# A change to a kernel

A Trainium2 kernel in raw Bass. Each change is traced through the code before it is run; then its result is given, and at the end why.

## The inputs

From the reference program:

~~~python
kernel_name = 'mk_gnn_preln_d4_gnn_r32_cd8cd6'
~~~

The reference program's inputs, by name, type and shape:

~~~text
x: float32 [3125, 128]
src: int32 [100000]
dst: int32 [100000]
edge_attr_16: float32 [100000, 16]
edge_attr_3: float32 [100000, 3]
L0_gnn_W_msg1: float32 [259, 128]
L0_gnn_b_msg1: float32 [128]
L0_gnn_W_msg2: float32 [128, 128]
L0_gnn_b_msg2: float32 [128]
L0_gnn_W_gate: float32 [256, 128]
L0_gnn_b_gate: float32 [128]
L0_gnn_W_upd1: float32 [256, 128]
L0_gnn_b_upd1: float32 [128]
L0_gnn_W_upd2: float32 [128, 128]
L0_gnn_b_upd2: float32 [128]
L0_gnn_ln_gamma: float32 [128]
L0_gnn_ln_beta: float32 [128]
L1_gnn_Ws: float32 [5, 128, 128]
L1_gnn_bs: float32 [5, 128]
L1_gnn_ews: float32 [5, 128, 16]
L1_gnn_ebs: float32 [5, 128]
L2_gnn_W1: float32 [128, 256]
L2_gnn_a1_src: float32 [256]
L2_gnn_a1_dst: float32 [256]
L2_gnn_b1: float32 [256]
L2_gnn_W2: float32 [256, 128]
L2_gnn_a2_src: float32 [128]
L2_gnn_a2_dst: float32 [128]
L2_gnn_b2: float32 [128]
L3_gnn_W: float32 [128, 128]
L3_gnn_att: float32 [4, 64]
~~~

## The kernel

This version passes the check below. Parts that the changes do not touch are left out, as marked.

~~~python
import concourse.bass as bass
from concourse import mybir
from contextlib import ExitStack
N, D, E = 3125, 128, 100000
P = 125
NT = N // P
EP = 128
ET = 4
CE = EP * ET
NC = 196
TILES = NC * ET
WD = 25
NW = N // WD
STEPS = NC + NW - 1
HP = NC // 2
FAR = 2048
KEYS = NT * WD
HOT = KEYS + 1
HALF_N = N // 2
AW = 1 + 16
# ... lines 21 to 24 left out
MW = AW + D
# ... lines 26 to 36 left out
RMAX = bass.bass_isa.ReduceOp.max
class Serial:
    def __init__(self, eng, sem, base=0):
        self.eng, self.sem, self.base, self.n = eng, sem, base, 0
    def __call__(self, ins):
        self.n += 1
        ins.then_inc(self.sem, 1)
        self.eng.wait_ge(self.sem, self.base + self.n)
# ... lines 45 to 48 left out
def prepare(nc, t, a, keep):
    with ExitStack() as ctx:
        sb = lambda n, s, d: ctx.enter_context(nc.sbuf_tensor("A_" + n, s, d))
        pb = lambda n, s, d: ctx.enter_context(nc.psum_tensor("A_" + n, s, d))
        sem = lambda n: ctx.enter_context(nc.semaphore("A_" + n))
        two = lambda n, s, d: [sb(f"{n}{u}", s, d) for u in range(2)]
# ... lines 55 to 62 left out
        hT = two("hT", [D, 4 * P], F32)
        w, b1 = sb("w", [D, 2 * D], F32), sb("b1", [P, D], F32)
        wc, wp = sb("wc", [3, D], F32), sb("wp", [3, 3, D], BF16)
        p_out, q_f = two("p_out", [P, 4, D], F32), sb("q_f", [P, 4, D], F32)
        q_part = [two(f"q_part{m}_", [P, 4, D], BF16) for m in range(3)]
# ... lines 68 to 73 left out
        step_id, left = sb("step_id", [EP, STEPS], F32), sb("left", [HP, 2, STEPS], F16)
# ... lines 75 to 79 left out
        (wloads, wc_in, feat_in, src_in, dst_in, last_in, iotas, chain, var_ready, std_ready, shift_ready, h_ready, hT_ps, hT_ready, pq_ps,
         p_ready, q_based, q_hi, q_rest, q_mid, q_ready, left_ready, cnt_ready, row_ready, row_stored, leave_ready, leave_stored,
         stored, tabled, zeroed, feat_hi, feat_rest, feat_mid, feat_lo, feat_stored, wp_ready, pad_stored) = (sem(n) for n in (
            "wloads", "wc_in", "feat_in", "src_in", "dst_in", "last_in", "iotas", "chain", "var_ready", "std_ready", "shift_ready",
            "h_ready", "hT_ps", "hT_ready", "pq_ps", "p_ready", "q_based", "q_hi", "q_rest", "q_mid", "q_ready", "left_ready", "cnt_ready",
            "row_ready", "row_stored", "leave_ready", "leave_stored", "stored", "tabled", "zeroed", "feat_hi", "feat_rest", "feat_mid",
            "feat_lo", "feat_stored", "wp_ready", "pad_stored"))
        x_in = [sem(f"x_in{u}") for u in range(B)]
        pq_stored = [sem(f"pq_stored{u}") for u in range(2)]
        h_stored = [sem(f"h_stored{u}") for u in range(B)]
# ... lines 90 to 94 left out
        def _(sp):
# ... lines 96 to 104 left out
            for g in range(G):
# ... lines 106 to 108 left out
                sp.wait_ge(p_ready, g + 1)
# ... lines 110 to 115 left out
            for m in range(3):
                sp.dma_start(t["Q"][m, N:N + 3 * WD, :], q_part[m][(G - 1) % 2][0:3 * WD, 0, :]).then_inc(pad_stored, 16)
# ... lines 118 to 125 left out
        def _(pool):
            i = nc.gpsimd.iota
            kw = dict(allow_small_or_imprecise_dtypes=True)
            i(edges_of[:, :], pattern=[[WD, NW - 1]], base=WD, channel_multiplier=0, **kw).then_inc(iotas, 1)
            i(step_id[:, :], pattern=[[1, STEPS]], base=0, channel_multiplier=0, **kw).then_inc(iotas, 1)
# ... lines 131 to 133 left out
            i(keep["iota_d"][:, :], pattern=[[1, WD]], base=0, channel_multiplier=0, **kw).then_inc(iotas, 1)
# ... lines 135 to 138 left out
        def _(act):
# ... lines 140 to 147 left out
            def feature(f):
# ... lines 149 to 151 left out
                nc.scalar.copy(feat_p[0][:], feat[:]).then_inc(feat_hi, 1)
                act.wait_ge(feat_rest, f + 1)
                nc.scalar.copy(feat_p[1][:], feat[:]).then_inc(feat_mid, 1)
# ... lines 155 to 165 left out
            def norm_tiles(g):
                i0, n = groups[g]
                act.wait_ge(shift_ready, g + 1)
                for q in range(n):
                    j = i0 + q
                    nc.scalar.activation(h[g % B][:, q, :], h[g % B][:, q, :], ACT.Relu, bias=dev[:, 1, j:j + 1], scale=dev[:, 0, j:j + 1]).then_inc(h_ready, 1)
            def p_tiles(g):
# ... lines 173 to 176 left out
                nc.scalar.copy(p_out[g % 2][:, 0:n, :], psP[g % 2][:, 0:n, :]).then_inc(p_ready, 1)
            def q_parts(g):
                n = groups[g][1]
                act.wait_ge(q_based, g + 1)
                nc.scalar.copy(q_part[0][g % 2][:, 0:n, :], q_f[:, 0:n, :]).then_inc(q_hi, 1)
                act.wait_ge(q_rest, g + 1)
                nc.scalar.copy(q_part[1][g % 2][:, 0:n, :], q_f[:, 0:n, :]).then_inc(q_mid, 1)
# ... lines 184 to 195 left out
            for g in range(G):
# ... lines 197 to 199 left out
                if g < 4:
                    for s in (2 * g, 2 * g + 1):
                        nc.scalar.copy(CT[:, 2 * s * N:2 * (s + 1) * N].bitcast(F32), zero_from).then_inc(zeroed, 1)
# ... lines 203 to 215 left out
            nc.scalar.copy(room[:, 0:N], zero_from).then_inc(zeroed, 1)
            nc.scalar.copy(room[:, N:(3 * N + 1) // 2], zero_from[:, 0:(N + 1) // 2]).then_inc(zeroed, 1)
            act.wait_ge(zeroed, 10)
        @block.tensor
        def _(pe):
            pe.wait_ge(left_ready, 1)
            for q in range(2):
                last = nc.tensor.matmul(psC[:, 0:STEPS], ones[:], left[:, q, :], start=q == 0, stop=q == 1)
            last.then_inc(cnt_ready, 1)
            def turn(g):
                i0, n = groups[g]
                if g >= 2:
                    pe.wait_ge(hT_ready, g - 1)
                for q in range(n):
                    pe.wait_ge(h_ready, i0 + q + 1)
                    last = nc.tensor.transpose(psT[g % 2][:, q * P:(q + 1) * P], h[g % B][:, q, :], keep["ident32"][0:P, 0:P])
# ... lines 232 to 234 left out
            for g, (i0, n) in enumerate(groups):
                if g + 1 < G:
                    turn(g + 1)
                pe.wait_ge(hT_ready, g + 1)
                if g >= 2:
                    pe.wait_ge(p_ready, g - 1)
# ... lines 241 to 247 left out
        def _(dve):
# ... lines 249 to 261 left out
            def spread(g):
# ... lines 263 to 266 left out
                v.scalar_tensor_tensor(out=dev[:, 1, c], in0=mv[:, c, 0], scalar=-1.0, in1=dev[:, 0, c], op0=ALU.mult, op1=ALU.mult).then_inc(shift_ready, 1)
            def turned(g):
# ... lines 269 to 272 left out
                v.tensor_copy(hT[g % 2][:, 0:w_], psT[g % 2][:, 0:w_]).then_inc(hT_ready, 1)
# ... lines 274 to 286 left out
            def windows(of, scale, shift):
                link(v.tensor_scalar(win[:], of, scale, shift, ALU.mult, ALU.add))
                link(v.tensor_scalar(win[:], win[:], ROUND, None, ALU.add))
                link(v.tensor_scalar(win[:], win[:], -ROUND, None, ALU.add))
            four = lambda x: x.rearrange("p (c t) -> p c t", t=ET)
            key, place = keep["ab"][:, :, 0:ET], keep["ab"][:, :, ET:2 * ET]
            def identities():
                dve.wait_ge(iotas, 5)
                link(v.tensor_copy(keep["ident32"][:], keep["iota_lo"]))
                link(v.tensor_scalar(keep["ident32"][:], keep["ident32"][:], keep["rowid"][:], None, ALU.is_equal))
                link(v.tensor_copy(keep["ident16"][:], keep["ident32"][:]))
# ... lines 298 to 311 left out
            def weight_parts():
# ... lines 313 to 317 left out
                for n in range(2):
                    last = v.tensor_scalar(third[:, n:n + 1], keep["rowid"][:], float(WD * (n + 1)), float(-WD), ALU.is_ge, ALU.mult)
                link(last)
                link(v.tensor_tensor(keep["rowmod"][:], keep["rowid"][:], third[:, 0:1], ALU.add))
                link(v.tensor_tensor(keep["rowmod"][:], keep["rowmod"][:], third[:, 1:2], ALU.add))
            def step_tables():
                dve.wait_ge(cnt_ready, 1)
                link(v.tensor_tensor(keep["far"][:], step_id[:], psC[:, 0:STEPS], ALU.subtract))
                link(v.tensor_copy(keep["chunk_of"], psC[96:97, 0:STEPS]))
                link(v.memset(keep["same"][0:WD, :], 0.0))
                link(v.tensor_tensor(keep["same"][0:WD, 1:STEPS], keep["far"][0:WD, 1:STEPS], keep["far"][0:WD, 0:STEPS - 1], ALU.is_equal))
                link(v.tensor_scalar(keep["base"][0:3 * WD, :], keep["far"][0:3 * WD, :], float(WD), float(-HALF_N), ALU.mult, ALU.add))
                link(v.tensor_scalar(keep["far"][:], keep["far"][:], float(FAR), None, ALU.mult))
            def feature(f):
                dve.wait_ge(feat_hi, f + 1)
                v.tensor_tensor(feat[:], feat[:], feat_p[0][:], ALU.subtract).then_inc(feat_rest, 1)
                dve.wait_ge(feat_mid, f + 1)
                v.tensor_tensor(feat_p[2][:], feat[:], feat_p[1][:], ALU.subtract).then_inc(feat_lo, 1)
            def edge_tables():
                dve.wait_ge(dst_in, 32)
                dve.wait_ge(src_in, 16)
                windows(dst[:], 1.0 / WD, -12.0 / WD)
                link(v.scalar_tensor_tensor(out=place, in0=four(win[:]), scalar=float(FAR - WD), in1=four(dst[:]), op0=ALU.mult, op1=ALU.add))
                dve.wait_ge(row_stored, 32)
                windows(keep["src"][:], 1.0 / P, -62.0 / P)
                link(v.scalar_tensor_tensor(out=keep["lo"][:], in0=win[:], scalar=float(-P), in1=keep["src"][:], op0=ALU.mult, op1=ALU.add))
                v.scalar_tensor_tensor(out=key, in0=four(win[:]), scalar=float(WD), in1=place, op0=ALU.mult, op1=ALU.add).then_inc(tabled, 1)
            for g in range(2):
                statistics(g)
                spread(g)
            identities()
            leaves()
            dve.wait_ge(wloads, 32)
            turned(0)
            for g in range(G):
                if g + 2 < G:
                    statistics(g + 2)
                    spread(g + 2)
                if g + 1 < G:
                    turned(g + 1)
                q_first(g)
                q_second(g)
                if g == 0:
                    weight_parts()
                    step_tables()
                if 1 <= g <= 3:
                    feature(g - 1)
                if g == 4:
                    edge_tables()
def edge_loop(nc, t, a, keep):
    with ExitStack() as ctx:
        sb = lambda n, s, d: ctx.enter_context(nc.sbuf_tensor("B_" + n, s, d))
        pb = lambda n, s, d: ctx.enter_context(nc.psum_tensor("B_" + n, s, d))
        sem = lambda n: ctx.enter_context(nc.semaphore("B_" + n))
# ... lines 372 to 377 stand in the diff
        rel = two("rel", [EP, 2 * ET], F32)
        hot_m, hot_lo = two("hot_m", [EP, ET, HOT], F16), two("hot_lo", [EP, ET, EP], F16)
        hot_d = [sb(f"hot_d{u}", [EP, ET, WD], F32) for u in range(V)]
        place, qw = two("place", [KQ, V * CE], F16), two("qw", [K, V, D], BF16)
        hT = [sb(f"hT{u}", [K, CE], BF16) for u in range(V)]
# ... lines 383 to 389 stand in the diff
        four_in = [sem(f"four_in{u}") for u in range(2)]
# ... lines 391 to 398 stand in the diff
        def window(k, c):
            if isinstance(k, int) and k == 0:
                return 0
            return nc.s_assert_within(k - c, 0, NW - 1, skip_runtime_bounds_check_because="each step before this one left a chunk or a window, so the step less its chunk is its window")
        def ahead(c, c0):
            return nc.s_assert_within(c - c0, 0, V - 1, skip_runtime_bounds_check_because="a step leaves at most one chunk, and the fourth step has three before it")
        def steps(eng, body):
            for u in range(U):
                body(u, u, 0)
            with eng.Fori(1, STEPS // U - 1) as i:
                for u in range(U):
                    body(i * U + u, u, i)
            for u in range(U):
                body(STEPS - U + u, u, STEPS // U - 1)
        def chunk(eng, k):
            return eng.value_load(keep["chunk_of"][0:1, bass.ds(k, 1)], min_val=0, max_val=NC - 1)
        @block.sync
        def _(sp):
            for u in range(2):
                for s in range(V):
                    sp.dma_start(qw[u][KQ:K, s, :], t["wq"]).then_inc(fixed, 16)
            def body(k, u, i):
                f, b = u % V, u // V
                c = chunk(sp, k)
                if f == 0:
                    sp.wait_ge(q_ps, k + V)
                    sp.wait_ge(attr_used, k + V)
                    sp.dma_start(place[b][:], row_v[:, bass.ds(c * CE, V * CE)].broadcast_to([KQ, V * CE])).then_inc(four_in[b], 16)
                    w0 = window(k, c)
                    for m in range(3):
                        q_rows = t["Q"][m, bass.ds(w0 * WD, V * WD), :].rearrange("(w r) n -> r w n", r=WD)
                        sp.dma_start(qw[b][m * WD:(m + 1) * WD, :, :], q_rows).then_inc(four_in[b], 16)
                    sp.dma_start(attr[b][:], a["attr16"][:, bass.ds(c, V), :, :]).then_inc(four_in[b], 16)
                sp.wait_ge(q_ps, k + 5)
                sp.dma_start(hT[f][KQ:K, :], feat_v[:, bass.ds(c * CE, CE)]).then_inc(feat_in[f], 16)
            steps(sp, body)
        @block.gpsimd
        def _(pool):
            for c in range(NC):
                if c >= RING:
                    gone = pool.value_load(keep["leave"][0:1, c - RING:c - RING + 1], min_val=0, max_val=STEPS - 1)
                    pool.wait_ge(pre_ready, gone + 3)
                    pool.sem_inc(go, 1)
                for q in range(ET):
                    nc.gpsimd.indirect_dma_start(
                        out=pg[:, c % RING, q, :], out_offset=None, in_=t["P"],
                        in_offset=bass.IndirectOffsetOnAxis(ap=keep["src"][:, c * ET + q:c * ET + q + 1], axis=0),
                    ).then_inc(landed[c % 2], 16)
                if c:
                    pool.wait_ge(landed[(c - 1) % 2], 16 * ET * ((c - 1) // 2 + 1))
                    pool.sem_inc(p_ready, 1)
            pool.wait_ge(landed[(NC - 1) % 2], 16 * ET * ((NC - 1) // 2 + 1))
            pool.sem_inc(p_ready, 1)
        @block.vector
        def _(dve):
# ... lines 454 to 462 stand in the diff
            chunks = {}
            def prepare_step(k, u, i):
                b, f, j = u % 2, u % V, u // V
                c = chunks[u] = chunk(dve, k)
                v.tensor_scalar(rel[b][:], keep["ab"][:, bass.ds(c, 1), :].squeeze(1), keep["far"][:, bass.ds(k, 1)], None, ALU.subtract).then_inc(rel_ready, 1)
                if f == 0:
                    chunks["first"] = c
                    dve.wait_ge(four_in[j], i * 80 + 80)
                at = 0 if f == 0 else ahead(c, chunks["first"])
                dve.wait_ge(feat_in[f], i * 32 + j * 16 + 16)
                v.tensor_scalar(hT[f][0:KQ, :], place[j][:, bass.ds(at * CE, CE)], keep["base"][0:KQ, bass.ds(k, 1)], keep["rowmod"][0:KQ, :], ALU.subtract, ALU.is_equal).then_inc(hT_ready, 1)
                v.tensor_copy(msg[f][:, :, 1:AW], attr[j][:, bass.ds(at, 1), :, :].squeeze(1)).then_inc(attr_used, 1)
                v.tensor_tensor(hot_lo[b][:], keep["iota_lo"].unsqueeze(1).broadcast_to([EP, ET, EP]),
                                keep["lo"][:, bass.ds(c * ET, ET)].unsqueeze(2).broadcast_to([EP, ET, EP]), ALU.is_equal)
                dve.wait_ge(rel_ready, k + 1)
                for q in range(ET):
                    last = v.tensor_scalar(hot_m[b][:, q, :], keep["iota_key"][:], rel[b][:, q:q + 1], None, ALU.is_equal)
                dve.wait_ge(g_ps, k + 1)
                v.tensor_tensor(hot_d[f][:], keep["iota_d"][:].unsqueeze(1).broadcast_to([EP, ET, WD]),
                                rel[b][:, ET:2 * ET].unsqueeze(2).broadcast_to([EP, ET, WD]), ALU.is_equal).then_inc(hot_ready, 1)
            def add(k, u, i):
                b, f = u % 2, u % V
                c = chunks[u]
# ... lines 486 to 503 stand in the diff
            act.wait_ge(primed, 1)
            chunks = {}
# ... lines 506 to 516 stand in the diff
            def body(k, u, i):
                b, f = u % 2, u % V
                c = chunks[u] = chunk(act, k)
# ... lines 520 to 535 stand in the diff
        def _(pe):
            pe.sem_inc(q_ps, 2 * V)
            pe.sem_inc(c_ps, 4)
            pe.sem_inc(g_ps, 4)
            pe.wait_ge(fixed, 32 * V)
            pe.wait_ge(primed, 1)
            chunks = {}
            def query(k, u):
                b, f, j = u % 2, u % V, u // V
                c = chunks[u] = chunk(pe, k)
                if f == 0:
                    chunks["first"] = c
                at = 0 if f == 0 else ahead(f + chunks["first"], c)
                pe.wait_ge(hT_ready, k + 1)
                pe.wait_ge(pre_ready, k + 1)
                for q in range(ET):
                    last = nc.tensor.matmul(psE[b][:, q, :], hT[f][:, q * EP:(q + 1) * EP], qw[j][:, bass.ds(at, 1), :].squeeze(1), start=True, stop=True)
                last.then_inc(q_ps, 1)
            def counts(k, u):
                b = u % 2
                pe.wait_ge(hot_ready, k + 1)
                for s in range(2):
                    s0, n = s * HALF[0], HALF[s]
                    pe.wait_ge(c_out, k * 2 + s + 1)
                    for q in range(ET):
                        nc.tensor.matmul(psC[b][s][:, 0:n * WD], hot_lo[b][:, q, :], hot_m[b][:, q, s0 * WD:(s0 + n) * WD], start=q == 0, stop=False)
            def carry(k, u):
                b = u % 2
                w = window(k, chunks[u])
                for s in range(2):
                    s0, n = s * HALF[0], HALF[s]
                    pe.wait_ge(c_out, k * 2 + s + 3)
                    nc.tensor.matmul(psC[b][s][:, 0:n * WD], keep["ident16"][:], CT[:, s0:s0 + n, bass.ds(w * WD, WD)], start=False, stop=True).then_inc(c_ps, 1)
# ... lines 569 to 578 stand in the diff
                    chunks[0] = chunks["first"] = chunk(pe, k)
                counts(k, u)
                if not (isinstance(k, int) and k == STEPS - 1):
                    query(k + 1, (u + 1) % U)
                if not (isinstance(k, int) and k == 0):
                    sum_up(k - 1, (u + U - 1) % U)
                carry(k, u)
            steps(pe, body)
            sum_up(STEPS - 1, U - 1)
def node_update(nc, t, a, keep):
    with ExitStack() as ctx:
        sb = lambda n, s, d: ctx.enter_context(nc.sbuf_tensor("C_" + n, s, d))
        pb = lambda n, s, d: ctx.enter_context(nc.psum_tensor("C_" + n, s, d))
        sem = lambda n: ctx.enter_context(nc.semaphore("C_" + n))
        two = lambda n, s, d: [sb(f"{n}{u}", s, d) for u in range(2)]
        GC = 4 * P
        groups = [(g, min(4, NT - g)) for g in range(0, NT, 4)]
        G = len(groups)
        CT = keep["CT"]
        ha, ext, deg = keep["ha"], keep["ext"], keep["deg"]
        wh, ws = sb("wh", [D, 2, D], F32), sb("ws", [D, 2, D], F32)
        bm2, wd, wu2 = sb("bm2", [D, 1], F32), sb("wd", [1, 2, D], F32), sb("wu2", [D, D], F32)
        bg, bu1, bu2 = sb("bg", [D, 1], F32), sb("bu1", [D, 1], F32), sb("bu2", [D, 1], F32)
        gamma, beta = sb("gamma", [P, D], F32), sb("beta", [P, D], F32)
        h = two("h", [P, 4, D], F32)
        x_all = sb("x", [P, NT, D], F32)
        x = [x_all[:, i0:i0 + n, :] for i0, n in groups]
        hT, gate, new = two("hT", [D, GC], F32), two("gate", [D, GC], F32), two("new", [D, GC], F32)
        s, sT, degT = two("s", [P, 4, MW], F32), sb("sT", [D, GC], F32), two("degT", [1, GC], F32)
        up = sb("up", [D, GC], F32)
        wm2, wa, wm2T = new[1][:, 0:D], new[1][:, D:3 * D].rearrange("p (k n) -> p k n", n=D), up[:, 0:D]
        part, cols = sb("part", [P, 4, AW], BF16), sb("cols", [P, 4, 2 * E0], F32)
        stats, mv, dev = sb("stats", [P, 2, 4, 6], F32), sb("mv", [P, 2, 4, 2], F32), sb("dev", [P, 2, 4, NT], F32)
        psH, psS, psU, psG, psV = (pb(n, [D, 512], F32) for n in ("psH", "psS", "psU", "psG", "psV"))
        psX = pb("psX", [EB, 512], F32)
        psO = [pb(f"psO{u}", [P, 4, D], F32) for u in range(2)]
        (loads, wT_ps, wT_out, w_ps, w_out, turned, hT_out, u_ps, g_ps, up_out, gate_out, v_ps, new_ready, back_ps, shift1, normed1,
         x_based, x_ready, shift2, h_ready, chain, diag, sT_out, eT_out, x_in, x_stored, var1, std1, var2, std2, biases, cols_ready, pchain) = (sem(n) for n in (
            "loads", "wT_ps", "wT_out", "w_ps", "w_out", "turned", "hT_out", "u_ps", "g_ps", "up_out", "gate_out", "v_ps", "new_ready",
            "back_ps", "shift1", "normed1", "x_based", "x_ready", "shift2", "h_ready", "chain", "diag", "sT_out", "eT_out", "x_in", "x_stored", "var1", "std1", "var2", "std2", "biases", "cols_ready", "pchain"))
        s_in = [sem(f"s_in{u}") for u in range(2)]
        h_in = [sem(f"h_in{u}") for u in range(2)]
        block = ctx.enter_context(nc.Block())
        def tiles(ap, g):
            i0, n = groups[g]
            return rows(ap)[:, i0:i0 + n, :]
        @block.sync
        def _(sp):
            def load(g):
                if g >= 2:
                    sp.wait_ge(turned, g - 1)
                sp.dma_start(h[g % 2][:, 0:groups[g][1], :], tiles(t["h"], g)).then_inc(h_in[g % 2], 16)
                sp.dma_start(s[g % 2][:, 0:groups[g][1], :], tiles(t["S"][0:N, :], g)).then_inc(s_in[g % 2], 16)
# ... lines 632 to 646 left out
        def _(pool):
# ... lines 648 to 655 left out
            def edge_parts(g):
# ... lines 657 to 660 left out
                sums, hi = s[g % 2][:, 0:n, 0:AW], part[:, 0:n, :]
                out = lambda b, m: cols[:, 0:n, b + 1 + m * AW:b + 1 + (m + 1) * AW]
                for b in (0, E0):
                    last = p.tensor_copy(cols[:, 0:n, b:b + 1], sums[:, :, 0:1])
                link(last)
                link(p.tensor_scalar(deg[:, i0:i0 + n], s[g % 2][:, 0:n, 0], 1.0, None, ALU.add))
                link(p.tensor_copy(sums[:, :, 0:1], deg[:, i0:i0 + n].unsqueeze(2)))
                for m in range(3):
                    link(p.tensor_copy(hi, sums))
                    if m < 2:
                        p.tensor_tensor(sums, sums, hi, ALU.subtract)
# ... lines 672 to 687 left out
        def _(pe):
            pe.wait_ge(loads, 16 * 7)
            nc.tensor.transpose(psV[:, 0:D], wm2, keep["ident32"][:]).then_inc(wT_ps, 1)
            pe.wait_ge(wT_out, 1)
            nc.tensor.matmul(psU[:, 0:2 * D], wm2T, new[1][:, D:3 * D], start=True, stop=True)
            nc.tensor.matmul(psG[0:1, 0:2 * D], bm2[:], new[1][:, D:3 * D], start=True, stop=True).then_inc(w_ps, 1)
            def turn(g):
# ... lines 695 to 703 left out
                for q in range(groups[g][1]):
                    c = slice(q * P, (q + 1) * P)
                    nc.tensor.transpose(psH[:, c], h[g % 2][:, q, :], keep["ident32"][0:P, 0:P])
                    nc.tensor.transpose(psS[:, c], s[g % 2][:, q, AW:MW], keep["ident32"][0:P, 0:P])
                    last = nc.tensor.transpose(psX[:, c], cols[:, q, 0:EB], keep["ident32"][0:P, 0:P])
                last.then_inc(turned, 1)
            def products(g):
# ... lines 711 to 714 left out
                for ps, k, out, done in ((psU, 1, up_out, u_ps), (psG, 0, gate_out, g_ps)):
# ... lines 716 to 719 left out
                    nc.tensor.matmul(ps[:, 0:w], wd[:, k, :], degT[g % 2][:, 0:w], start=False, stop=True).then_inc(done, 1)
# ... lines 721 to 726 left out
            def back(g):
# ... lines 728 to 732 left out
                for q in range(groups[g][1]):
                    last = nc.tensor.transpose(psO[g % 2][:, q, :], new[g % 2][:, q * P:(q + 1) * P], keep["ident32"][:])
# ... lines 735 to 744 left out
        def _(act):
# ... lines 746 to 750 left out
            def take(g):
# ... lines 752 to 755 left out
                if g >= 2:
                    act.wait_ge(g_ps, g - 1)
                    act.wait_ge(new_ready, g - 1)
                nc.scalar.copy(hT[g % 2][:, 0:w], psH[:, 0:w]).then_inc(hT_out, 1)
                nc.scalar.copy(degT[g % 2][:, 0:w], psX[0:1, 0:w])
                i0 = groups[g][0]
                b, c0 = (0, i0 * P) if i0 < EARLY_T else (E0, (i0 - EARLY_T) * P)
                nc.scalar.copy(ext[b:b + EP3, c0:c0 + w], psX[b:b + EP3, 0:w]).then_inc(eT_out, 1)
            def root(g, k, ready, done):
                if 0 <= g < G:
                    i0, n = groups[g]
                    act.wait_ge(ready, g + 1)
                    nc.scalar.activation(dev[:, k, 1, i0:i0 + n], dev[:, k, 0, i0:i0 + n], ACT.Sqrt).then_inc(done, 1)
            def norm_first(g):
# ... lines 770 to 773 left out
                for q in range(n):
                    last = nc.scalar.activation(ha[:, i0 + q, 1:D + 1], psO[g % 2][:, q, :], ACT.Identity, bias=dev[:, 0, 2, i0 + q:i0 + q + 1], scale=dev[:, 0, 3, i0 + q:i0 + q + 1])
                last.then_inc(normed1, 1)
            def norm_second(g):
# ... lines 778 to 781 left out
                for q in range(n):
                    last = nc.scalar.activation(ha[:, i0 + q, 1:D + 1], x[g][:, q, :], ACT.Relu, bias=dev[:, 1, 2, i0 + q:i0 + q + 1], scale=dev[:, 1, 3, i0 + q:i0 + q + 1])
# ... lines 784 to 786 left out
            for g in range(G + 2):
                take(g + 1)
                if g < G:
# ... lines 790 to 794 left out
                    act.wait_ge(g_ps, g + 1)
                    if g >= 2:
                        act.wait_ge(new_ready, g - 1)
                    nc.scalar.activation(gate[g % 2][:, 0:w], psG[:, 0:w], ACT.Sigmoid, bias=bg[:]).then_inc(gate_out, 1)
# ... lines 799 to 804 left out
        def _(dve):
# ... lines 806 to 811 left out
            v.tensor_copy(wd[:], psG[0:1, 0:2 * D].rearrange("p (k n) -> p k n", n=D)).then_inc(w_out, 1)
# ... lines 813 to 821 left out
            def spread(g, k, done, ready):
                if 0 <= g < G:
                    i0, n = groups[g]
                    c = slice(i0, i0 + n)
                    dve.wait_ge(done, g + 1)
                    link(v.reciprocal(dev[:, k, 3, c], dev[:, k, 1, c]))
                    v.scalar_tensor_tensor(out=dev[:, k, 2, c], in0=mv[:, k, 0:n, 0], scalar=-1.0, in1=dev[:, k, 3, c], op0=ALU.mult, op1=ALU.mult).then_inc(ready, 1)
# ... lines 829 to 832 left out
            def second(g):
# ... lines 834 to 838 left out
                link(v.tensor_tensor(og, og, gamma[:].unsqueeze(1).broadcast_to([P, n, D]), ALU.mult))
# ... lines 840 to 843 left out
            def take(g):
                if g < G:
                    w = groups[g][1] * P
                    dve.wait_ge(turned, g + 1)
                    if g:
                        dve.wait_ge(g_ps, g)
# ... lines 850 to 852 left out
            for g in range(G + 2):
                take(g + 1)
                if g < G:
# ... lines 856 to 862 left out
                    link(v.tensor_tensor(new[g % 2][:, c], new[g % 2][:, c], gate[g % 2][:, c], ALU.mult))
# ... lines 864 to 868 left out
def sage(nc, t, a, keep):
    with ExitStack() as ctx:
        sb = lambda n, s, d: ctx.enter_context(nc.sbuf_tensor("D_" + n, s, d))
        pb = lambda n, s, d: ctx.enter_context(nc.psum_tensor("D_" + n, s, d))
        sem = lambda n: ctx.enter_context(nc.semaphore("D_" + n))
        L, NB, XB = 5, 3, 3
# ... lines 875 to 877 left out
        GF = len(first)
        U = GF + L * NT
# ... lines 880 to 895 left out
        psT, psG = [pb(f"psT{u}", [D, 512], F32) for u in range(2)], [pb(f"psG{u}", [P, 512], F32) for u in range(2)]
        psC = pb("psC", [D, 512], F32)
        (loads, w_in, ew_ps, ewT_out, ewW_ps, ewW_out, va_ps, va_out, z_ready, sums, turned, hT_ready, g_ps, p0, rest_ready, p1,
         parts_ready, x_ready, var_ready, sd_ready, norm_ready, h_ready, consts, chain) = (sem(n) for n in (
            "loads", "w_in", "ew_ps", "ewT_out", "ewW_ps", "ewW_out", "va_ps", "va_out", "z_ready", "sums", "turned", "hT_ready", "g_ps",
            "p0", "rest_ready", "p1", "parts_ready", "x_ready", "var_ready", "sd_ready", "norm_ready", "h_ready", "consts", "chain"))
        square_ready, bound_ps, bound_sq, bound_root, col_out = (sem(n) for n in ("square_ready", "bound_ps", "bound_sq", "bound_root", "col_out"))
        x_in, x_stored = [sem(f"x_in{u}") for u in range(XB)], [sem(f"x_stored{u}") for u in range(XB)]
# ... lines 904 to 922 left out
        def _(pe):
            def turn_first(q):
# ... lines 925 to 927 left out
                if q >= 2:
                    pe.wait_ge(hT_ready, q - 1)
                for c in range(n):
                    last = nc.tensor.transpose(psT[q % 2][:, c * P:(c + 1) * P], ha[:, i0 + c, 1:D + 1], keep["ident32"][:])
                last.then_inc(turned, 1)
            def product_first(q):
                i0, n = first[q]
                pe.wait_ge(hT_ready, q + 1)
                if q >= 2:
                    pe.wait_ge(rest_ready, q - 1)
                for c in range(n):
                    last = nc.tensor.matmul(psG[q % 2][:, c * D:(c + 1) * D], hT4[q % 2][:, c * P:(c + 1) * P], W[:, 0, :], start=True, stop=True)
                last.then_inc(g_ps, 1)
            def turn(n):
# ... lines 942 to 948 left out
                pe.wait_ge(hT_ready, q - 1)
                nc.tensor.transpose(psT[q % 2][:, 0:P], of, keep["ident32"][:]).then_inc(turned, 1)
            def product(n):
                l, j, q = n // NT, n % NT, n - NT + GF
                pe.wait_ge(hT_ready, q + 1)
# ... lines 954 to 957 left out
                if n >= M:
                    nc.tensor.matmul(psG[q % 2][:, 0:2], hT[:, q % 2, :], va[:], start=True, stop=True).then_inc(g_ps, 1)
                else:
                    nc.tensor.matmul(psG[q % 2][:, 0:D], hT[:, q % 2, :], W[:, l, :], start=True, stop=True).then_inc(g_ps, 1)
            turn_first(0)
            pe.wait_ge(w_in, 16)
            for q in range(GF):
                turn_first(q + 1)
                product_first(q)
                if q == 1:
                    pe.wait_ge(loads, 16 * 6)
                    for l in range(L):
                        last = nc.tensor.transpose(psB[0][:, l * 32:l * 32 + AW], ew[:, l, :], keep["ident32"][0:AW, 0:AW])
# ... lines 971 to 986 left out
            for m in range(M):
# ... lines 988 to 1006 left out
                last.then_inc(sums, 1)
# ... lines 1008 to 1011 left out
        def _(act):
# ... lines 1013 to 1018 left out
            def split_first(q):
                i0, n = first[q]
                act.wait_ge(turned, q + 1)
                if q >= 2:
                    act.wait_ge(g_ps, q - 1)
                nc.scalar.activation(hT4[q % 2][:, 0:n * P], psT[q % 2][:, 0:n * P], ACT.Relu).then_inc(hT_ready, 1)
                act.wait_ge(g_ps, q + 1)
                three = lambda ap: ap[:, 0:n * D].rearrange("p (j n) -> p j n", n=D)
                nc.scalar.copy(parts[0][:, i0:i0 + n, 0:D], three(psG[q % 2])).then_inc(p0, 1)
                act.wait_ge(rest_ready, q + 1)
                nc.scalar.copy(parts[0][:, i0:i0 + n, D:2 * D], three(rest4[q % 2])).then_inc(p1, 1)
            def turned_out(n):
                q = n - NT + GF
                act.wait_ge(turned, q + 1)
                act.wait_ge(g_ps, q - 1)
                nc.scalar.activation(hT[:, q % 2, :], psT[q % 2][:, 0:P], ACT.Relu).then_inc(hT_ready, 1)
            def split(n):
                l, j, q = n // NT, n % NT, n - NT + GF
                turned_out(n)
                act.wait_ge(g_ps, q + 1)
                to = parts[l % 2]
                nc.scalar.activation(to[:, j, 0:D], psG[q % 2][:, 0:D], ACT.Identity, scale=rdeg[:, j:j + 1]).then_inc(p0, 1)
                act.wait_ge(rest_ready, q + 1)
                nc.scalar.copy(to[:, j, D:2 * D], rest[:, q % 2, :]).then_inc(p1, 1)
# ... lines 1043 to 1048 left out
            for j in range(NT):
# ... lines 1050 to 1052 left out
                nc.scalar.activation(ha[:, j, 1:D + 1], x[:, j % XB, :], ACT.Relu, bias=dev[:, 3, j:j + 1], scale=dev[:, 2, j:j + 1]).then_inc(h_ready, 1)
# ... lines 1054 to 1057 left out
        def _(dve):
# ... lines 1059 to 1066 left out
            def turned_weights():
# ... lines 1068 to 1078 left out
                v.tensor_scalar(square, square, va[:, 0:1], va[:, 0:1], ALU.mult, ALU.mult).then_inc(square_ready, 1)
# ... lines 1080 to 1089 left out
            def split_first(q):
# ... lines 1091 to 1094 left out
                v.tensor_tensor(three(rest4[q % 2]), three(psG[q % 2]), part(0), ALU.subtract).then_inc(rest_ready, 1)
                dve.wait_ge(p1, q + 1)
                v.tensor_tensor(part(2), three(rest4[q % 2]), part(1), ALU.subtract).then_inc(parts_ready, 1)
            def split(n):
# ... lines 1099 to 1101 left out
                v.scalar_tensor_tensor(out=r, in0=psG[q % 2][:, 0:D], scalar=rdeg[:, j:j + 1], in1=to[:, j, 0:D], op0=ALU.mult, op1=ALU.subtract).then_inc(rest_ready, 1)
# ... lines 1103 to 1113 left out
            def maxima(j):
                dve.wait_ge(g_ps, U - NT + j + 1)
                if j == 0:
                    link(v.memset(acc, 0.0))
                v.tensor_copy(ha[:, j, D + 1:D + 3], psG[(U - NT + j) % 2][:, 0:2]).then_inc(col_out, 1)
                dve.wait_ge(col_out, j + 1)
                link(v.tensor_scalar(pos[:, j % 2:j % 2 + 1], ha[:, j, D + 1:D + 2], bound[:, 3:4], 0.5, ALU.mult, ALU.add))
# ... lines 1121 to 1123 left out
            link(v.tensor_scalar(bound[:, 3:4], bound[:, 2:3], 0.25, None, ALU.mult))
            for m in range(M):
                dve.wait_ge(sums, m + 1)
# ... lines 1127 to 1136 left out
                v.scalar_tensor_tensor(out=xj, in0=z[:, m % NB, :], scalar=rdeg[:, j:j + 1], in1=xj, op0=ALU.mult, op1=ALU.add).then_inc(x_ready, 1)
# ... lines 1138 to 1143 left out
                v.scalar_tensor_tensor(out=dev[:, 3, j:j + 1], in0=mv[:, 0:1], scalar=-1.0, in1=dev[:, 2, j:j + 1], op0=ALU.mult, op1=ALU.mult).then_inc(norm_ready, 1)
# ... lines 1145 to 1148 left out
def attend(nc, t, a, keep, name, second):
    with ExitStack() as ctx:
        sb = lambda n, s, d: ctx.enter_context(nc.sbuf_tensor(f"{name}_{n}", s, d))
        pb = lambda n, s, d: ctx.enter_context(nc.psum_tensor(f"{name}_{n}", s, d))
        sem = lambda n: ctx.enter_context(nc.semaphore(f"{name}_{n}"))
# ... lines 1154 to 1177 left out
        (chain, amax, amax_all, masked, turned, mx_out, zeroed, b_ready, b_ps, bT_ready, rows_stored, x_ready, e_ready, w_ready, w_used,
         x_stored, rz_ready, loads, v_ps, v_ready, o_ready, o_turned, oT_out, r_ps, r_out, z_ps, z_out, x_in, x_based, x_new, var_ready,
         sd_ready, norm_ready, cleared) = (sem(n) for n in (
# ... lines 1181 to 1183 left out
        row_in, stored = [sem(f"row_in{u}") for u in range(2)], [sem(f"stored{u}") for u in range(2)]
# ... lines 1185 to 1199 left out
        def due(g, k, step):
            at = g - NT - k
            c, at = at // NT, at % NT
            return c * CB + at // step if at >= 0 and 0 <= c < NCH and at % step == 0 and at // step < CB else None
# ... lines 1204 to 1262 left out
        def _(dve):
# ... lines 1264 to 1268 left out
            link(v.tensor_scalar(as8, a_s, 0.8, None, ALU.mult))
            link(v.tensor_scalar(as2, a_s, 0.2, None, ALU.mult))
            if second:
# ... lines 1272 to 1276 left out
                link(v.tensor_scalar(big, a_s, one[:, 2:3], 0.25, ALU.mult, ALU.mult))
                link(v.tensor_scalar(pos, big, 0.5, None, ALU.add))
                base = link.n
                with dve.Fori(0, NT) as s:
                    step = Serial(dve, chain, base + s)
                    step(v.scalar_tensor_tensor(out=acc, in0=CT[:, bass.ds(s * N, N)], scalar=pos[:, bass.ds(s, 1)],
                                                in1=acc, op0=ALU.min, op1=ALU.max))
                link.n += NT
            dve.sem_inc(masked, 1)
# ... lines 1286 to 1298 left out
            link(v.tensor_scalar(mx, mx, -0.5, 4.0, ALU.add, ALU.mult))
            link(v.scalar_tensor_tensor(out=mx, in0=mx, scalar=largest, in1=a_d, op0=ALU.mult, op1=ALU.add))
            link(v.scalar_tensor_tensor(out=m, in0=mx, scalar=0.2, in1=mx, op0=ALU.mult, op1=ALU.max))
            v.tensor_tensor(b12[:, 0:NT], a_d, m, ALU.subtract)
            v.scalar_tensor_tensor(out=b12[:, NT:2 * NT], in0=a_d, scalar=0.2, in1=m, op0=ALU.mult, op1=ALU.subtract).then_inc(b_ready, 1)
# ... lines 1304 to 1314 left out
            def weight(g):
# ... lines 1316 to 1319 left out
                v.scalar_tensor_tensor(out=w[g % SLOTS], in0=w[g % SLOTS], scalar=2.0, in1=CT[:, s * N + c * CW:s * N + (c + 1) * CW], op0=ALU.min, op1=ALU.mult).then_inc(w_ready, 1)
# ... lines 1321 to 1327 left out
            def renew(n):
                c, j = n // CB, n % CB
                k, at = place(j)
# ... lines 1331 to 1333 left out
                v.scalar_tensor_tensor(out=x[:, n, :], in0=psO[c % 2][k][:, at + 1:at + DA], scalar=rz[:, c % 2, j:j + 1], in1=x[:, n, :], op0=ALU.mult, op1=ALU.add).then_inc(x_new, 1)
# ... lines 1335 to 1339 left out
            def scales(n):
                c = n // CB
                if n % CB == 0:
# ... lines 1343 to 1346 left out
                    v.scalar_tensor_tensor(out=dev[:, 3, :], in0=mv[:, :, 0], scalar=-1.0, in1=dev[:, 2, :], op0=ALU.mult, op1=ALU.mult).then_inc(norm_ready, 1)
# ... lines 1348 to 1365 left out
        def _(act):
# ... lines 1367 to 1371 left out
            def divide(n):
                c, j = n // CB, n % CB
                k, at = place(j)
# ... lines 1375 to 1378 left out
                nc.scalar.activation(o[:, n % 2, :], psO[c % 2][k][:, at + 1:at + DA], ACT.Copy, scale=rz[:, c % 2, j:j + 1]).then_inc(o_ready, 1)
# ... lines 1380 to 1383 left out
            def normal(n):
# ... lines 1385 to 1389 left out
                nc.scalar.activation(o[:, n % 2, :], x[:, n, :], ACT.Relu, bias=dev[:, 3, j:j + 1], scale=dev[:, 2, j:j + 1]).then_inc(o_ready, 1)
            def turned_out(n):
# ... lines 1392 to 1394 left out
                nc.scalar.copy(oT[:, n % 2, :], psT[n % TB][:, 0:P]).then_inc(oT_out, 1)
# ... lines 1396 to 1402 left out
            def rows_out(n):
                act.wait_ge(z_ps, n + 1)
                z = psZ[n % ZB][0:P, 0:WZ]
                if second:
# ... lines 1407 to 1410 left out
                    nc.scalar.copy(tab[:, c % 2, j, :], z).then_inc(z_out, 1)
                else:
                    nc.scalar.copy(keep["ha2"][:, n, 1:1 + WZ], z).then_inc(z_out, 1)
# ... lines 1414 to 1426 left out
        def _(pe):
# ... lines 1428 to 1435 left out
            for g in range(0, NT, 4):
# ... lines 1437 to 1440 left out
                for q in range(n):
                    last = nc.tensor.transpose(psX[b][0:P, q * P:(q + 1) * P], acc[:, (g + q) * P:(g + q + 1) * P], keep["ident32"][:])
                last.then_inc(turned, 1)
            pe.wait_ge(b_ready, 1)
            nc.tensor.transpose(psT[0][0:2 * NT, 0:P], b12[:], keep["ident32"][:]).then_inc(b_ps, 1)
# ... lines 1446 to 1448 left out
            def sums(g):
# ... lines 1450 to 1458 left out
                for j in range(CB):
                    k, at = place(j)
                    last = nc.tensor.matmul(psO[c % 2][k][:, at:at + DA], w[g % SLOTS][:, j * P:(j + 1) * P], ha[:, s, 0:DA], start=False, stop=s == NT - 1 and j in (2, 4))
                last.then_inc(w_used, 1)
            def turn(n):
# ... lines 1464 to 1466 left out
                nc.tensor.transpose(psT[n % TB][:, 0:P], o[:, n % 2, :], keep["ident32"][:]).then_inc(o_turned, 1)
# ... lines 1468 to 1486 left out
            for g in range(ENDS):
                sums(g)
# ... lines 1489 to 1495 left out
def top_attention(nc, t, a, keep, out):
    with ExitStack() as ctx:
        sb = lambda n, s, d: ctx.enter_context(nc.sbuf_tensor("F3_" + n, s, d))
        pb = lambda n, s, d: ctx.enter_context(nc.psum_tensor("F3_" + n, s, d))
        sem = lambda n: ctx.enter_context(nc.semaphore("F3_" + n))
# ... lines 1501 to 1529 left out
        (chain, turned, aj_out, aj_stored, row_in, signs, d_ready, key_ps, key_out, picked, idx_ready, mixed, z_ready, e_ready, o_ready, o_stored) = (
            sem(n) for n in ("chain", "turned", "aj_out", "aj_stored", "row_in", "signs", "d_ready", "key_ps", "key_out", "picked", "idx_ready",
                             "mixed", "z_ready", "e_ready", "o_ready", "o_stored"))
        ct_ready, low_ready, el_ready, closed = (sem(n) for n in ("ct_ready", "low_ready", "el_ready", "closed"))
        x_in = [sem(f"x_in{u}") for u in range(2)]
        gathered = [sem(f"gathered{u}") for u in range(2)]
# ... lines 1536 to 1566 left out
        def _(pool):
            for T in range(TILES_ALL):
# ... lines 1569 to 1572 left out
                for i in range(TOP):
                    nc.gpsimd.indirect_dma_start(
                        out=got[G % 2][:, (T % GT) * TOP + i, :], out_offset=None, in_=t["tab"],
                        in_offset=bass.IndirectOffsetOnAxis(ap=index[:, u * TOP + i:u * TOP + i + 1], axis=0),
                    ).then_inc(gathered[G % 2], 16)
        @block.tensor
        def _(pe):
            nc.tensor.transpose(psA[:], keep["aj"].rearrange("p g j -> p (g j)"), keep["ident32"]).then_inc(turned, 1)
# ... lines 1581 to 1592 left out
        def _(act):
            act.wait_ge(turned, 1)
            nc.scalar.copy(ajT[:], psA[:]).then_inc(aj_out, 1)
            def sign(h, j):
                at = h * NT + j
                if j == 0:
                    act.wait_ge(row_in, 16 * (h + 1))
                for k, c, n in ((0, 0, JW), (1, JW, N - JW)):
                    if at + k:
                        act.wait_ge(signs, 2 * at + k)
                    nc.scalar.activation(junk[:, 0:n], row[0:P, c:c + n], ACT.Sign, bias=keep["aj"][:, h, j:j + 1], scale=-1.0,
                                         accum_out=rho[:, k, at:at + 1]).then_inc(signs, 1)
            for j in range(NT):
                sign(0, j)
            for T in range(TILES_ALL):
# ... lines 1608 to 1610 left out
                for q, (c, w) in enumerate(cols):
                    act.wait_ge(key_ps, Q * T + q + 1)
                    nc.scalar.copy(key[T % 2][:, c:c + w], psK[:, q, 0:w]).then_inc(key_out, 1)
# ... lines 1614 to 1623 left out
        def _(dve):
# ... lines 1625 to 1631 left out
            def make_ready(s):
                for c0 in range(0, N, SW):
                    n = min(SW, N - c0)
                    c = CT[:, s * N + c0:s * N + c0 + n]
                    v.tensor_scalar(scratch[:, 0:n], c, 0.0, ABSENT, ALU.is_equal, ALU.mult)
# ... lines 1637 to 1642 left out
            def ranks(g):
                dve.wait_ge(signs, 2 * NT * (g + 1))
                link(v.tensor_tensor(rank[:], rho[:, 0, g * NT:(g + 1) * NT], rho[:, 1, g * NT:(g + 1) * NT], ALU.add))
                link(v.tensor_scalar(rank[:], rank[:], 0.5, None, ALU.mult))
# ... lines 1647 to 1650 left out
                for j in range(NT):
                    last = v.tensor_scalar(drow[:, j * P:(j + 1) * P], keep["ident16"], rank[:, j:j + 1], None, ALU.mult)
                last.then_inc(d_ready, 1)
            def weigh(G):
# ... lines 1655 to 1662 left out
                link(v.tensor_tensor(cnt[:], cnt[:], r[:], ALU.mult))
# ... lines 1664 to 1668 left out
                link(v.tensor_scalar(r[:], r[:], -1.0, float(TOP), ALU.mult, ALU.add))
# ... lines 1670 to 1672 left out
                link(v.scalar_tensor_tensor(out=r[:], in0=z[:], scalar=0.2, in1=z[:], op0=ALU.mult, op1=ALU.max))
                link(v.tensor_tensor(three(e[:]), three(r[:]), three(r[:])[:, :, 0:1].broadcast_to([P, GT, TOP]), ALU.subtract))
                v.tensor_scalar(e[:], e[:], 0.0, None, ALU.min).then_inc(z_ready, 1)
            def mix(G):
# ... lines 1677 to 1687 left out
                dve.sem_inc(mixed, 1)
# ... lines 1689 to 1725 left out
def program(nc, a, out):
# ... lines 1727 to 1733 left out
    with ExitStack() as ctx:
        sb = lambda n, s, d: ctx.enter_context(nc.sbuf_tensor(n, s, d))
        keep = {
            "ident32": sb("ident32", [EP, EP], F32), "ident16": sb("ident16", [EP, EP], F16),
            "CT_all": sb("counts_T", [EP, NT * N + 1], F16),
            "landed": [ctx.enter_context(nc.semaphore(f"landed{u}")) for u in range(2)],
# ... lines 1740 to 1811 left out
~~~

## The check

Each version is built for the chip and then run in the instruction-level simulator with its race detector on. The run must end, and the outputs must be finite and agree with the reference within bounds. A version can fail by a data race, a semaphore race, a deadlock, NaN or inf, wrong values, a read of memory that it has not written, or a refusal by the build. The simulator fills memory that was never written with NaN and refuses most reads of bytes that still belong to an earlier tile. The race detector takes semaphore waits and drains, with what follows from them, as order. Queue order serves between TensorE's matmuls and transposes, except in the row-tile case below; on another engine it does not order a compute instruction's write after an earlier compute instruction's read, whatever the distance. It also counts as data races, when nothing orders them, two engines on one PSUM bank and 32-partition quadrant, reads included; two matmuls from different row tiles of one tiling mode into one bank and quadrant; and two Pool instructions in which different Q7 cores both read or both write the same 16 partitions, the cores being counted from each operand's start partition. A wait on an engine's compute instruction covers its earlier compute instructions. Most reads of SBUF or PSUM bytes last written under another tensor's name are refused, padding included.

## Change 1, to the kernel above

~~~diff
--- before.py
+++ after.py
@@ -372,6 +372,7 @@
         two = lambda n, s, d: [sb(f"{n}{u}", s, d) for u in range(2)]
         V = 4
         U = 2 * V
+        LAG = 3
         KQ = 3 * WD
         K = KQ + 27
         CT = keep["CT_all"][:, 0:NT * N].rearrange("p (s d) -> p s d", d=N)
@@ -383,7 +384,7 @@
         attr = two("attr", [EP, V, ET, 16], F32)
         pg = sb("pg", [EP, RING, ET, D], F32)
         msg = [sb(f"msg{u}", [EP, ET, MW], F32) for u in range(V)]
-        prev, sums = two("prev", [WD, MW], F32), two("sums", [WD, V, MW], F32)
+        run, sums = two("run", [WD, MW], F32), two("sums", [WD, V, MW], F32)
         psE = [pb(f"psE{u}", [EP, ET, D], F32) for u in range(2)]
         psC = [[pb(f"psC{u}{b}", [EP, 512], F32) for b in range(2)] for u in range(2)]
         psG = [pb(f"psG{u}", [WD, 512], F32) for u in range(2)]
@@ -391,8 +392,8 @@
         feat_in = [sem(f"feat_in{u}") for u in range(V)]
         sums_stored = [sem(f"sums_stored{u}") for u in range(2)]
         landed = keep["landed"]
-        (fixed, primed, rel_ready, hT_ready, hot_ready, q_ps, c_ps, g_ps, pre_ready, relu_done, c_out, g_out, p_ready, attr_used, go) = (sem(n) for n in (
-            "fixed", "primed", "rel_ready", "hT_ready", "hot_ready", "q_ps", "c_ps", "g_ps", "pre_ready", "relu_done", "c_out", "g_out", "p_ready", "attr_used", "go"))
+        (fixed, primed, rel_ready, hT_ready, hot_ready, q_ps, c_ps, g_ps, pre_ready, relu_done, c_out, g_out, p_ready, attr_used, go, run_ready) = (sem(n) for n in (
+            "fixed", "primed", "rel_ready", "hT_ready", "hot_ready", "q_ps", "c_ps", "g_ps", "pre_ready", "relu_done", "c_out", "g_out", "p_ready", "attr_used", "go", "run_ready"))
         row_v = t["row"].rearrange("(o e) -> o e", o=1)
         feat_v = t["feat"].rearrange("r m f e -> (r m f) e")
         block = ctx.enter_context(nc.Block())
@@ -454,9 +455,10 @@
             v = nc.vector
             dve.sem_inc(pre_ready, 2)
             dve.sem_inc(attr_used, 2 * V)
+            dve.sem_inc(run_ready, 2)
             for u in range(2):
-                v.memset(prev[u][:], 0.0)
                 v.memset(sums[u][:], 0.0)
+            v.memset(run[1][:], 0.0)
             for u in range(V):
                 last = v.memset(msg[u][:, :, 0:1], 1.0)
             last.then_inc(primed, 1)
@@ -486,18 +488,28 @@
                 dve.wait_ge(p_ready, c + 1)
                 dve.wait_ge(q_ps, k + 2 * V + 1)
                 v.tensor_tensor(msg[f][:, :, 17:MW], psE[b][:], pg[:, bass.ds(c % RING, 1), :, :].squeeze(1), ALU.add).then_inc(pre_ready, 1)
+            def add_sums(k, u):
+                b = u % 2
+                dve.wait_ge(g_ps, k + 5)
+                dve.wait_ge(g_out, k + 1)
+                dve.wait_ge(run_ready, k + 2)
+                v.scalar_tensor_tensor(out=run[b][:], in0=run[1 - b][:], scalar=keep["same"][0:WD, bass.ds(k, 1)], in1=psG[b][:, 0:MW], op0=ALU.mult, op1=ALU.add).then_inc(run_ready, 1)
             prepare_step(0, 0, 0)
             def body(k, u, i):
                 last = isinstance(k, int) and k == STEPS - 1
+                if not (isinstance(k, int) and k < LAG):
+                    add_sums(k - LAG, (u - LAG) % U)
                 if u == 0 and not (isinstance(k, int) and k == 0):
                     chunks[0] = chunks["first"] = chunk(dve, k)
                 add(k, u, i)
                 if not last:
                     prepare_step(k + 1, (u + 1) % U, i + (u + 1) // U)
             steps(dve, body)
+            for k in range(STEPS - LAG, STEPS):
+                add_sums(k, k % U)
         @block.scalar
         def _(act):
-            act.sem_inc(g_out, 1)
+            act.sem_inc(g_out, 2)
             act.sem_inc(c_out, 4)
             for u in range(2):
                 act.sem_inc(sums_stored[u], 16)
@@ -506,11 +518,11 @@
             def take_sums(k, u, i, c, c0):
                 b, f, j = u % 2, u % V, u // V
                 at = 0 if f == 0 else ahead(f + c0, c)
-                act.wait_ge(g_ps, k + 5)
-                nc.scalar.activation(prev[b][:], psG[b][:, 0:MW], ACT.Copy, scale=keep["same"][0:WD, bass.ds(k + 1, 1)])
-                nc.scalar.copy(sums[j][:, bass.ds(at, 1), :].squeeze(1), psG[b][:, 0:MW]).then_inc(g_out, 1)
+                act.wait_ge(run_ready, k + 3)
+                act.wait_ge(g_out, k + 2)
+                nc.scalar.copy(sums[j][:, bass.ds(at, 1), :].squeeze(1), run[b][:]).then_inc(g_out, 1)
                 if f == V - 1:
-                    act.wait_ge(g_out, k + 2)
+                    act.wait_ge(g_out, k + 3)
                     act.wait_ge(sums_stored[1 - j], i * 16 + 16 + 16 * j)
                     out_rows = t["S"][bass.ds(window(k - f, c0) * WD, V * WD), :].rearrange("(w r) n -> r w n", r=WD)
                     act.dma_start(out_rows, sums[j][:]).then_inc(sums_stored[j], 16)
@@ -520,16 +532,18 @@
                 w = window(k, c)
                 act.wait_ge(pre_ready, k + 3)
                 nc.scalar.activation(msg[f][:, :, 17:MW], msg[f][:, :, 17:MW], ACT.Relu).then_inc(relu_done, 1)
-                if u:
-                    take_sums(k - 1, u - 1, i, chunks[u - 1], chunks[(u - 1) // V * V])
-                elif not (isinstance(k, int) and k == 0):
-                    take_sums(k - 1, U - 1, i - 1, chunk(act, k - 1), chunk(act, k - V))
+                if u >= LAG:
+                    take_sums(k - LAG, u - LAG, i, chunks[u - LAG], chunks[(u - LAG) // V * V])
+                elif not (isinstance(k, int) and k < LAG):
+                    done = u - LAG + U
+                    take_sums(k - LAG, done, i - 1, chunk(act, k - LAG), chunk(act, k - LAG - done % V))
                 for s in range(2):
                     act.wait_ge(c_ps, k * 2 + s + 5)
                     s0, n = s * HALF[0], HALF[s]
                     nc.scalar.copy(CT[:, s0:s0 + n, bass.ds(w * WD, WD)], psC[b][s][:, 0:n * WD].rearrange("p (s d) -> p s d", d=WD)).then_inc(c_out, 1)
             steps(act, body)
-            take_sums(STEPS - 1, U - 1, STEPS // U - 1, chunks[U - 1], chunks[V])
+            for u in range(U - LAG, U):
+                take_sums(STEPS - U + u, u, STEPS // U - 1, chunks[u], chunks[V])
             for u in range(2):
                 act.wait_ge(sums_stored[u], 16 * (STEPS // U) + 16)
         @block.tensor
@@ -569,10 +583,10 @@
             def sum_up(k, u):
                 b, f = u % 2, u % V
                 pe.wait_ge(relu_done, k + 1)
-                pe.wait_ge(g_out, k + 1)
+                pe.wait_ge(run_ready, k + 1)
                 for q in range(ET):
-                    nc.tensor.matmul(psG[b][:, 0:MW], hot_d[f][:, q, :], msg[f][:, q, :], start=q == 0, stop=False)
-                nc.tensor.matmul(psG[b][:, 0:MW], keep["ident32"][0:WD, 0:WD], prev[1 - b][:], start=False, stop=True).then_inc(g_ps, 1)
+                    last = nc.tensor.matmul(psG[b][:, 0:MW], hot_d[f][:, q, :], msg[f][:, q, :], start=q == 0, stop=q == ET - 1)
+                last.then_inc(g_ps, 1)
             query(0, 0)
             def body(k, u, i):
                 if u == 0 and not (isinstance(k, int) and k == 0):
~~~

### Trace

1. The hunks in order.
 - `LAG = 3` is added beside V=4, U=8; STEPS = 196+125-1 = 320, which is 40 groups of 8.
 - `prev` becomes `run`, two [WD, MW] fp32 tiles of the same shape.
 - Semaphore `run_ready` is added.
 - DVE prologue: `run_ready` gets 2, and only `run[1]` is zeroed.
 - DVE: new `add_sums`, called for k-3 at the head of each body, with three tail calls.
 - ACT: `g_out` starts at 2; `take_sums` copies `run[b]` instead of `psG[b]`, and its waits change.
 - ACT body: it calls `take_sums` for step k-3, with new chunk loads and a three-call tail.
 - PE `sum_up`: it waits on `run_ready`, drops the identity matmul and closes at q=3.

2. Arithmetic of the carry. Before, `prev` was psG[k] times same[k+1], added on PE into psG[k+1]. Now `run[b] = run[1-b] * same[k] + psG[b]`. The tables set same[:, 0] = 0 by memset and same[k] = 1 where the window equals step k-1's, so the index moves from k+1 to k correctly. At k=0, b=0 and in0 is `run[1]`, all zero and finite, so no NaN enters through 0 times garbage. `run[0]` is written in full at k=0 before k=1 reads it. Who orders the `run[1]` memset before add_sums(0) on the same queue? `run_ready >= 2` comes from a `sem_inc`, so it does not. But add_sums(0) also waits `g_ps >= 5`, which only sum_up(0) supplies; PE passed `primed >= 1`, set by a DVE memset issued after `run[1]`'s. That chain orders it.

3. Values of `run_ready`: initial 2, and k+3 after add_sums(k). add_sums(k) waits k+2, hence add_sums(k-1) complete. That covers the read of run[1-b] and the overwrite of run[b], which add_sums(k-1) read as in0. All increments come from DVE and are chained, so no wait can be met by a wrong one.

4. Values of `g_out`: initial 2, and k+3 after take_sums(k). add_sums(k) waits k+1, which is take_sums(k-2), the earlier ACT reader of run[b]. Check k=2: it waits 3, so take_sums(0) is done. For k=0 and 1 the initial 2 suffices and no reader exists. take_sums(k) waits `run_ready >= k+3`, which is add_sums(k) itself, and `g_out >= k+2`, which is take_sums(k-1). Before the store, `g_out >= k+3` is the step's own copy, so the DMA reads landed sums. These agree with the new initial value.

5. PSUM. sum_up(k) waits `run_ready >= k+1`, i.e. add_sums(k-2), the last reader of psG[b]. add_sums(k) waits `g_ps >= k+5`; with 4 initially, that is sum_up(k). ACT no longer touches psG, and psG0 and psG1 are each 512 fp32 wide, one 2 KiB bank. The Trainium skill's PSUM page makes any two engines on one bank and quadrant collide, reads included; here each pair is separated by these waits. The accumulation group is q=0 start, q=3 stop, without another group in the bank.

6. Operands of the new op: in0 in SBUF, in1 in PSUM, scalar [WD,1] in SBUF, output SBUF. The skill's PSUM page allows VectorE one tensor input from PSUM, and there is exactly one. All start at partition 0 by 25 rows. `bass.ds(k, 1)` as a DVE scalar is the form already used for `far`. Legal.

7. Do removed waits leave other buffers open? ACT used to wait on g_ps, and PE on g_out. msg[f] at step k is rewritten in prepare_step(k) and add(k); its last reader is sum_up(k-4). add(k-1) waits `q_ps >= k+8`, which is query(k-1), issued in PE body k-2; sum_up(k-4) sits in PE body k-3, earlier, so it is covered. hot_d[f] waits `g_ps >= k+1`, exactly sum_up(k-4). hot_m[b] and hot_lo[b] were last read by counts(k-2), which precedes query(k-1). The CT copies keep `c_ps` and `c_out`. None of these depended on the lost waits.

8. Is there a cycle? DVE body k begins with add_sums(k-3), needing sum_up(k-3) in PE body k-2. Ahead of that on PE stand counts(k-2), needing hot_ready k-1, and query(k-1), needing prepare_step(k-1) from DVE body k-2 and add(k-3). sum_up(k-3) itself needs relu(k-3), from add(k-3), and add_sums(k-5), at DVE body k-2. Its other need, take_sums(k-5), is in ACT body k-2, after relu(k-2), and uses add_sums(k-5). ACT body k-3 needs carry(k-3), in PE body k-3. Every dependency goes to an earlier body on DVE, so there is no cycle.

9. First and middle trips. Bodies 0 to 2 skip add_sums and take_sums, and body 3 handles step 0 with `chunks[0]`. In the loop, u=0, k=8: step 5, `done` = 5, first-of-four index 8-3-1 = 4; correct. u=1: step 6, index 4. u=2: step 7, index 9+1-3-3 = 4. For u=7, step 4 of that group, the first is chunks[4]. The parity (u-3)%8%2 matches k-3. The `i - 1` for crossing steps gives the right group number.

10. Store ring. Step 3 of group 0 waits sums_stored[1] >= 16, the initial credit; step 7 waits sums_stored[0] >= 32, the first store. The copies stay in step order, so a write into the other half of sums follows the wait for its old store.

11. Tail. DVE body 319 runs add_sums(316), then 317, 318, 319. sum_up(319) waits 320, which add_sums(317) gives. add_sums(318) waits g_out 319, from take_sums(316) in ACT body 319; add_sums(319) waits 320, from the tail's take_sums(317). ACT's tail u = 5, 6, 7 gives steps 317 to 319 with chunks[4] as first. The final store totals are unchanged at 16*40+16. Everything drains.

12. Build limits: SBUF size is unchanged and one semaphore is added. More ACT chunk values stay live, about five; register allocation cannot be formed from the printed lines, but the growth is small.

13. Weighing: the riskiest new access is DVE rewriting `run[b]` while ACT may still copy it, closed by `dve.wait_ge(g_out, k + 1)`. The first read of `run[1]` closes through `primed` and `g_ps`. No fault was found, so the forecast is a pass, with a residue for register pressure.

Verdict before the run: it passes the check (chance of passing: 90 in 100).

### Result

The version passed the check. It also gave the right result on a Trainium2 chip.

## Why change 1 passed

A near version failed with a data race:

~~~text
RaceCondition: Single-core race (core 0)
WRITE(B_sums0) without proper synchronization with prior op WRITE(B_sums0) which is Activation instruction #124, but this WRITE is only synchronized with Activation instructions through #122.
Prior Instruction I-8362 : ACT TensorCopy wait:S[B_run_ready]>=3 out=[dt.float32@B_sums0_set:[[580, 25], [1, 145]]] in=[dt.float32@B_run0_set:[[145, 25], [1, 145]]]  update:S[B_g_out]++1
Current Instruction I-8395 : ACT TensorCopy out=[dt.float32@B_sums0_set:R[Activation_tmp_8404][[580, 25], [1, 145]]] in=[dt.float32@B_run1_set:[[145, 25], [1, 145]]]  update:S[B_g_out]++1
~~~

From that version to this one:

~~~diff
--- before.py
+++ after.py
@@ -520,4 +520,5 @@
                 at = 0 if f == 0 else ahead(f + c0, c)
                 act.wait_ge(run_ready, k + 3)
+                act.wait_ge(g_out, k + 2)
                 nc.scalar.copy(sums[j][:, bass.ds(at, 1), :].squeeze(1), run[b][:]).then_inc(g_out, 1)
                 if f == V - 1:
~~~

The easiest place to break is the overwrite in `sums[j]`. While steps stay in one window and advance chunks, `at` can repeat, so consecutive ACT copies can write the same slot.

Previously `act.wait_ge(g_ps, k + 5)` ordered them: `sum_up(k)` on PE first passed `pe.wait_ge(g_out, k + 1)`, where `g_out` started at 1, so the copy of step k-1 was complete. The change drops that chain. `run_ready >= k + 3` carries only `dve.wait_ge(g_out, k + 1)`, and with `g_out` now starting at 2 that proves only step k-2.

The near version lacked `act.wait_ge(g_out, k + 2)`. Its message names I-8362, which waits `B_run_ready>=3` (step 0) and reads run0, and I-8395, which reads run1 (likely step 1) with a register offset into `B_sums0`. At step 1 the DVE wait is met by the initial 2, so nothing orders the copies. The added wait requires 3, which only the copy of step 0 can supply.

The rule comes from the check: waits order accesses, and ACT queue order does not serve. The Trainium skill calls ScalarE's queue strict FIFO; whether the unordered pair would do harm on a chip was not run.

The trace in hindsight. Step 4 decided the case: `take_sums(k) waits `run_ready >= k+3`` plus `g_out >= k+2`, with `g_out` at k+3 after the copy of step k; the recount agrees. But it never asked what that second wait protects. Step 10 says "The copies stay in step order" without noting that two steps can write one slot of `sums`, and step 13 ranks the rewrite of `run[b]` as riskiest, while the near version failed on `sums`. Step 12 left register allocation open without printed evidence; the successful build settles it. The remaining chains in steps 2, 3, 5, 7, 8 and 11 recount correctly.

To carry over. When a cross-engine wait is replaced, compute which earlier same-engine write the old chain proved complete and which the new chain proves, above all where a register offset lets consecutive writes reach the same slot.
